# A change to a kernel

A Trainium2 kernel in Tile for eight cores. Each change is traced through the code before it is run; then its result is given, and at the end why.

## The inputs

From the reference program:

~~~python
kernel_name = 'mk_conv_preact_d1_conv_nchw128_13a5b9'
~~~

The reference program's inputs, by name, type and shape, before any split over the cores:

~~~text
x: bfloat16 [2, 128, 256, 256]
L0_conv_D: bfloat16 [1, 128]
L0_conv_A_re0: bfloat16 [128, 64]
L0_conv_A_im0: bfloat16 [128, 64]
L0_conv_C_re0: bfloat16 [2, 128, 64]
L0_conv_C_im0: bfloat16 [2, 128, 64]
L0_conv_log_dt0: bfloat16 [128]
L0_conv_A_re1: bfloat16 [128, 64]
L0_conv_A_im1: bfloat16 [128, 64]
L0_conv_C_re1: bfloat16 [2, 128, 64]
L0_conv_C_im1: bfloat16 [2, 128, 64]
L0_conv_log_dt1: bfloat16 [128]
~~~

## The kernel

This version passes the check below.

~~~python
import math
import concourse.bass as bass
from concourse import mybir
from concourse.kernels.custom_comms.operand import get_peer_info
from concourse.libnrt import PhysicalAddress, logical_to_physical_core_id
BF = mybir.dt.bfloat16
F32 = mybir.dt.float32
I32 = mybir.dt.int32
A = mybir.AluOpType
ACTF = mybir.ActivationFunctionType
MAGIC = float(1.5 * 2**23)
PI2 = 2.0 * math.pi
S = 3
NCH = 8
FIRST = (1, 1, 2)
def input_shard_spec():
    ch = ("core_a", "core_b", "hbm")
    spec = {"x": (None, ch, None, None), "L0_conv_D": (None, ch)}
    for k in "01":
        spec["L0_conv_A_re" + k] = (ch, None)
        spec["L0_conv_A_im" + k] = (ch, None)
        spec["L0_conv_C_re" + k] = (None, ch, None)
        spec["L0_conv_C_im" + k] = (None, ch, None)
        spec["L0_conv_log_dt" + k] = (ch,)
    return spec
def pieces(k):
    sizes = FIRST if k == 0 else (4,)
    lo = 0
    for n in sizes:
        yield lo, lo + n
        lo += n
def rev(ap, start, count):
    return bass.AP(ap.tensor, ap.offset + start * ap.ap[1][0], [list(ap.ap[0]), [-ap.ap[1][0], count]])
def bc(ap, dims):
    return bass.AP(ap.tensor, ap.offset, [list(ap.ap[0])] + [list(d) for d in dims])
def kernel(tc, ins, outs):
    nc = tc.nc
    out = outs[0]
    ins = {n: h[tuple(slice(None) for _ in h.shape)] for n, h in ins.items()}
    x = ins["x"]
    ov = out.rearrange("b c (p q) w -> p b c (q w)", p=128)
    xv = x.rearrange("b c (p q) w -> p b c (q w)", p=128)
    with (
        tc.sbuf_pool(name="const", bufs=1) as cp,
        tc.sbuf_pool(name="prep", bufs=1) as pp,
        tc.sbuf_pool(name="work", bufs=3) as wp,
        tc.tile_pool(name="scr", bufs=1, space=bass.MemoryType.DRAM) as dp,
        tc.psum_pool(name="psp", bufs=1) as psp,
        tc.psum_pool(name="pst", bufs=2) as pst,
        tc.psum_pool(name="psz", bufs=2) as psz,
        tc.psum_pool(name="psy", bufs=2) as psy,
    ):
        X = [cp.tile([128, 4, 512], BF, name=f"X{k}") for k in range(NCH)]
        O = [cp.tile([128, 4, 512], BF, name=f"O{k}") for k in range(NCH)]
        R = cp.tile([128, 7, S, 4, 512], BF, name="R")
        V_, S_, P_, G_ = nc.vector, nc.scalar, nc.tensor, nc.gpsimd
        order = tc.manual_schedule(
            engines={
                mybir.EngineType.PE,
                mybir.EngineType.DVE,
                mybir.EngineType.Activation,
                mybir.EngineType.SP,
                mybir.EngineType.Pool,
            }
        )
        order.__enter__()
        S_.preload_act_table(ACTF.Exp)
        ident = cp.tile([64, 64], BF, name="ident")
        li = cp.tile([128, 40], I32, name="li")
        G_.memset(ident[:], 0.0)
        G_.iota(li[:, 0:8], pattern=[[32, 8]], base=0, channel_multiplier=0)
        G_.iota(li[:, 8:40], pattern=[[1, 32]], base=0, channel_multiplier=0)
        G_.affine_select(
            out=ident[:], in_=ident[:], compare_op=A.not_equal, fill=1.0, base=0, pattern=[[-1, 64]], channel_multiplier=1
        )
        pA = cp.tile([16, 2, 2, 64], BF, name="pA")
        pC = cp.tile([32, 2, 2, 64], BF, name="pC")
        ldt = cp.tile([128, 2, 16], BF, name="ldt")
        Db = cp.tile([128, 16], BF, name="Db")
        def load_x(k):
            g, b = k // 2, k % 2
            nc.sync.dma_start(out=X[k][:], in_=xv[:, b, 4 * g : 4 * g + 4])
        for k in range(2):
            S_.dma_start(out=ldt[:, k], in_=ins[f"L0_conv_log_dt{k}"].partition_broadcast(128))
            nc.sync.dma_start(out=pA[:, 1, k], in_=ins[f"L0_conv_A_im{k}"])
            G_.dma_start(out=pC[:, 1, k], in_=ins[f"L0_conv_C_im{k}"].rearrange("d h n -> (d h) n"))
        for k in range(2):
            S_.dma_start(out=pA[:, 0, k], in_=ins[f"L0_conv_A_re{k}"])
            nc.sync.dma_start(out=pC[:, 0, k], in_=ins[f"L0_conv_C_re{k}"].rearrange("d h n -> (d h) n"))
        G_.dma_start(out=Db[:], in_=ins["L0_conv_D"].rearrange("o h -> (o h)").partition_broadcast(128))
        for k in range(5):
            load_x(k)
        L = cp.tile([128, 40], F32, name="L")
        V_.tensor_copy(L[:], li[:])
        phi = cp.tile([128, 5], F32, name="phi")
        for half, vals in enumerate(((0.25, 0.5, 0.25, 0.25, 0.0), (0.5, -0.25, 0.0, 0.25, 0.0))):
            for j, v in enumerate(vals):
                V_.memset(phi[64 * half : 64 * half + 64, j : j + 1], v)
        ones = cp.tile([128, 128], F32, name="ones")
        V_.memset(ones[:], 1.0 / 128.0)
        eps = cp.tile([128, 1], F32, name="eps")
        V_.memset(eps[:], 1e-5)
        PTA = pst.tile([128, 2, 4, 2, 4], F32, name="PTA", tag="tb")
        PTC = pst.tile([128, 4, 4, 2, 4], F32, name="PTC", tag="tb")
        halves = [slice(0, 64), slice(64, 128)]
        for rows in halves:
            for j in range(2):
                for k in range(2):
                    P_.matmul(PTA[rows, j, :, k, :], pA[:, j, k], ident[0:16, 0:16], start=True, stop=True)
        for rows in halves:
            for j in range(2):
                for k in range(2):
                    P_.matmul(PTC[rows, 2 * j : 2 * j + 2, :, k, :], pC[:, j, k], ident[0:32, 0:32], start=True, stop=True)
        dt = cp.tile([128, 32], F32, name="dt")
        S_.activation(
            dt[:].rearrange("p (g k h) -> p k g h", g=4, k=2), ldt[:].rearrange("p k (g h) -> p k g h", g=4), ACTF.Exp
        )
        PA = cp.tile([128, 2, 32], F32, name="PA")
        PC = cp.tile([128, 4, 32], F32, name="PC")
        ar = cp.tile([128, 32], F32, name="ar")
        at = cp.tile([128, 32], F32, name="at")
        V_.tensor_copy(PA[:], PTA[:].rearrange("p j g k h -> p j (g k h)"))
        V_.tensor_tensor(ar[:], PA[:, 0], dt[:], A.mult)
        XE = [pp.tile([128, 8, 40], F32, name=f"xe{g}") for g in range(4)]
        SB = [pp.tile([128, 192 if g == 0 else 128], F32, name=f"sb{g}") for g in range(4)]
        SV = [pp.tile([128, 8, 32], F32, name=f"sv{g}") for g in range(4)]
        E1 = cp.tile([128, 32], F32, name="E1")
        S_.activation(E1[:], ar[:], ACTF.Exp)
        def amplitudes(g):
            xl = XE[g]
            V_.tensor_tensor(xl[:], bc(ar[:, 8 * g :], [[1, 8], [0, 40]]), bc(L[:], [[0, 8], [1, 40]]), A.mult)
            S_.activation(xl[:], xl[:], ACTF.Exp)
        def phases(g):
            e8 = at[:, 8 * g :]
            n = 192 if g == 0 else 128
            ya = pp.tile([128, 8, 8], F32, name=f"ya{g}", tag="ya", bufs=2)
            ta = pp.tile([128, 192], F32, name=f"ta{g}", tag="ta", bufs=2)
            yb = pp.tile([128, 8, 32], F32, name=f"yb{g}", tag="yb", bufs=2)
            tv = yb[:].rearrange("p e b -> p (e b)")
            ra = pp.tile([128, 192], F32, name=f"ra{g}", tag="ra")
            rv = pp.tile([128, 256], F32, name=f"rv{g}", tag="rv")
            V_.tensor_tensor(ya[:], bc(e8, [[1, 8], [0, 8]]), bc(L[:], [[0, 8], [1, 8]]), A.mult)
            V_.tensor_tensor(yb[:], bc(e8, [[1, 8], [0, 32]]), bc(L[:, 8:40], [[0, 8], [1, 32]]), A.mult)
            V_.tensor_tensor(
                ta[:, 0:128].rearrange("p (v e a) -> p v e a", v=2, e=8),
                bc(ya[:], [[0, 2], [8, 8], [1, 8]]),
                bc(phi[:], [[1, 2], [0, 8], [0, 8]]),
                A.add,
            )
            if g == 0:
                V_.tensor_tensor(
                    ta[:, 128:192].rearrange("p (v e) -> p v e", v=2),
                    bc(at[:], [[0, 2], [1, 32]]),
                    bc(phi[:, 3:5], [[1, 2], [0, 32]]),
                    A.add,
                )
            V_.tensor_scalar(tv, tv, phi[:, 2:3], None, A.add)
            V_.tensor_scalar(ra[:, 0:n], ta[:, 0:n], MAGIC, MAGIC, A.add, A.subtract)
            V_.tensor_scalar(rv[:], tv, MAGIC, MAGIC, A.add, A.subtract)
            V_.tensor_tensor(ra[:, 0:n], ta[:, 0:n], ra[:, 0:n], A.subtract)
            V_.tensor_tensor(rv[:], tv, rv[:], A.subtract)
            S_.activation(SB[g][:], ra[:, 0:n], ACTF.Sin, scale=PI2)
            S_.activation(SV[g][:].rearrange("p e b -> p (e b)"), rv[:], ACTF.Sin, scale=PI2)
        V_.scalar_tensor_tensor(at[:], PA[:, 1], 1.0 / PI2, dt[:], A.mult, A.mult)
        amplitudes(0)
        S_.activation(PC[:], PTC[:].rearrange("p j g k h -> p j (g k h)"), ACTF.Copy)
        S_.preload_act_table(ACTF.Sin)
        def small(name, n=1):
            return cp.tile([128, n, 32], F32, name=name)
        sq, inv, wv, q1, q2, Gv = small("sq", 2), small("inv"), small("wv", 2), small("q1", 4), small("q2", 4), small("Gv", 4)
        G_.tensor_tensor(sq[:], PA[:], PA[:], A.mult)
        G_.tensor_tensor(inv[:, 0], sq[:, 0], sq[:, 1], A.add)
        phases(0)
        V_.reciprocal(inv[:], inv[:])
        G_.tensor_scalar(wv[:], PA[:], 2.0, None, A.mult)
        G_.tensor_tensor(wv[:], wv[:], bc(inv[:], [[0, 2], [1, 32]]), A.mult)
        G_.tensor_tensor(q1[:], PC[:], bc(wv[:, 0], [[0, 4], [1, 32]]), A.mult)
        G_.tensor_tensor(q2[:], PC[:], bc(wv[:, 1], [[0, 4], [1, 32]]), A.mult)
        G_.tensor_tensor(Gv[:, 0:2], q1[:, 0:2], q2[:, 2:4], A.add)
        G_.tensor_tensor(Gv[:, 2:4], q1[:, 2:4], q2[:, 0:2], A.subtract)
        def backwards(ap, n):
            return bass.AP(ap.tensor, ap.offset + n - 1, [list(ap.ap[0]), [-1, n]])
        ec, h1, h2 = small("ec", 2), small("h1", 4), small("h2", 4)
        K = small("K", 4)
        KS = {}
        def taps(g):
            xe, sb, sv = XE[g], SB[g], SV[g]
            if g == 0:
                V_.tensor_tensor(
                    ec[:], sb[:, 128:192].rearrange("p (v e) -> p v e", v=2), bc(E1[:], [[0, 2], [1, 32]]), A.mult
                )
            V_.tensor_tensor(
                sb[:, 0:128].rearrange("p (v e a) -> p v e a", v=2, e=8),
                sb[:, 0:128].rearrange("p (v e a) -> p v e a", v=2, e=8),
                bc(xe[:], [[0, 2], [40, 8], [1, 8]]),
                A.mult,
            )
            if g == 0:
                V_.tensor_scalar(ec[:, 0], ec[:, 0], 1.0, None, A.subtract)
                V_.tensor_tensor(h2[:], Gv[:], bc(ec[:, 1], [[0, 4], [1, 32]]), A.mult)
                V_.tensor_tensor(h1[:], Gv[:], bc(ec[:, 0], [[0, 4], [1, 32]]), A.mult)
            V_.tensor_tensor(sv[:], sv[:], xe[:, :, 8:40], A.mult)
            if g == 0:
                V_.tensor_tensor(K[:, 0:2], h1[:, 0:2], h2[:, 2:4], A.subtract)
                V_.tensor_tensor(K[:, 2:4], h1[:, 2:4], h2[:, 0:2], A.add)
            M = pp.tile([128, 2, 8, 8], F32, name=f"M{g}", tag="M", bufs=2)
            t = pp.tile([128, 2, 8, 8], F32, name=f"t{g}", tag="t", bufs=2)
            for c in range(2):
                for dst, part in ((M, 0), (t, 1)):
                    first, way = (7, -1) if c == 0 else (0, 1)
                    V_.tensor_tensor(
                        dst[:, c],
                        bc(K[:, 2 * part + c, 8 * g :], [[1, 8], [0, 8]]),
                        bc(sb[:, 64 * part + first :], [[8, 8], [way, 8]]),
                        A.mult,
                    )
            V_.tensor_tensor(M[:], M[:], t[:], A.add)
            kp = pst.tile([8, 8, 2, 32], F32, name=f"kp{g}", tag="tb")
            for e in range(8):
                P_.matmul(kp[:, e, 0], M[:, 0, e], backwards(sv[:, e], 32), start=True, stop=True)
                P_.matmul(kp[:, e, 1], M[:, 1, e], sv[:, e], start=True, stop=True)
            KS[g] = pp.tile([8, 8, 2, 32], BF, name=f"ks{g}", tag="ks", bufs=2)
            S_.activation(KS[g][:], kp[:], ACTF.Copy)
        T = {}
        taps(0)
        scr = dp.tile([8, 512], BF, name="scr")
        nc.sync.dma_start(out=scr[:].rearrange("e (c a b) -> a e c b", c=2, a=8), in_=KS[0][:])
        load_x(5)
        T[0] = cp.tile([128, 8, 258], BF, name="T0", tag="T", bufs=2)
        nc.sync.dma_start(
            out=T[0][:, :, 0:257], in_=bass.AP(scr[:].tensor, scr[:].offset, [[2, 128], [512, 8], [1, 257]])
        )
        for k in range(6, 8):
            load_x(k)
        sel = cp.tile([8, 2, 4, 64], BF, name="sel")
        G_.memset(sel[:], 0.0)
        G_.affine_select(
            out=sel[:],
            in_=sel[:],
            compare_op=A.not_equal,
            fill=1.0,
            base=0,
            pattern=[[32, 2], [1, 4], [-1, 64]],
            channel_multiplier=4,
        )
        spread = cp.tile([32, 4, 128], BF, name="spread")
        G_.memset(spread[:], 0.0)
        G_.affine_select(
            out=spread[:],
            in_=spread[:],
            compare_op=A.not_equal,
            fill=1.0,
            base=0,
            pattern=[[1, 4], [-1, 128]],
            channel_multiplier=4,
        )
        BW = {}
        def windows(g):
            k8 = pp.tile([64, 8, 8], BF, name=f"k8{g}", tag="k8", bufs=2)
            B = BW[g] = pp.tile([32, 8, 264], BF, name=f"B{g}", tag="B", bufs=2)
            T[g] = cp.tile([128, 8, 258], BF, name=f"T{g}", tag="T", bufs=2)
            def rows():
                kk = pst.tile([64, 8, 8], F32, name=f"kk{g}", tag="tb")
                for i in range(8):
                    c, j = divmod(i, 4)
                    P_.matmul(kk[:], sel[:, c, j], KS[g][:, :, c, 8 * j : 8 * j + 8], start=i == 0, stop=i == 7)
                S_.activation(k8[:], kk[:], ACTF.Copy)
            def shifts(lo):
                n = min(8, 33 - lo)
                sh = pst.tile([32, 8, 8, 8], F32, name=f"sh{g}_{lo}", tag="tb")
                for m in range(n):
                    P_.matmul(sh[:, m], ident[:, lo + m : lo + m + 32], k8[:], start=True, stop=True)
                S_.activation(
                    B[:, :, 8 * lo : 8 * (lo + n)].rearrange("p e (m j) -> p m e j", j=8), sh[:, 0:n], ACTF.Copy
                )
            def column(e):
                tp = pst.tile([128, 257], F32, name=f"tp{g}_{e}", tag="tb")
                for j in range(4):
                    P_.matmul(tp[:], spread[:, j], B[:, e, 2 * j : 2 * j + 257], start=j == 0, stop=j == 3)
                S_.activation(T[g][:, e, 0:257], tp[:], ACTF.Copy)
            return [rows] + [lambda lo=lo: shifts(lo) for lo in range(0, 33, 8)] + [
                lambda e=e: column(e) for e in (0, 4, 1, 5, 2, 6, 3, 7)
            ]
        XN = {}
        def stats(k):
            g = k // 2
            bs = wp.tile([128, 4, 6], F32, name=f"bs{k}", tag="bs")
            mv = wp.tile([128, 2], F32, name=f"mv{k}", tag="mv")
            st = wp.tile([128, 4], F32, name=f"st{k}", tag="st")
            sc = wp.tile([128, 2, 4], F32, name=f"sc{k}", tag="sc")
            XN[k] = wp.tile([128, 4, 512], BF, name=f"xn{k}", tag="xn", bufs=2)
            def total():
                V_.bn_aggr(mv[:], bs[:])
                V_.scalar_tensor_tensor(mv[:, 1:2], mv[:, 0:1], mv[:, 0:1], mv[:, 1:2], A.mult, A.add)
                sp = psp.tile([128, 2], F32, name=f"sp{k}", tag="sp")
                P_.matmul(sp[:], ones[:], mv[:], start=True, stop=True)
                V_.tensor_copy(st[:, 0:2], sp[:])
                V_.tensor_tensor(st[:, 2:3], st[:, 0:1], st[:, 0:1], A.mult)
                V_.tensor_tensor(st[:, 3:4], st[:, 1:2], st[:, 2:3], A.subtract)
                V_.tensor_scalar(st[:, 3:4], st[:, 3:4], 0.0, None, A.max)
                S_.activation(st[:, 3:4], st[:, 3:4], ACTF.Sqrt, bias=eps[:])
            def scales():
                V_.reciprocal(st[:, 1:2], st[:, 3:4])
                V_.scalar_tensor_tensor(st[:, 2:3], st[:, 0:1], -1.0, st[:, 1:2], A.mult, A.mult)
                d4 = Db[:, 4 * g : 4 * g + 4]
                V_.tensor_scalar(sc[:, 0], d4, st[:, 1:2], 1.0, A.mult, A.add)
                V_.tensor_scalar(sc[:, 1], d4, st[:, 2:3], None, A.mult)
                V_.tensor_scalar(XN[k][:], X[k][:], st[:, 1:2], st[:, 2:3], A.mult, A.add)
            def skip(c):
                lo, hi = sc[:, 0, c : c + 1], sc[:, 1, c : c + 1]
                if k == 0 or c % 2:
                    S_.activation(O[k][:, c], X[k][:, c], ACTF.Identity, bias=hi, scale=lo)
                else:
                    V_.tensor_scalar(O[k][:, c], X[k][:, c], lo, hi, A.mult, A.add)
            return (
                [lambda c=c: V_.bn_stats(bs[:, c], X[k][:, c]) for c in range(4)]
                + [total, scales]
                + [lambda c=c: skip(c) for c in range(4)]
            )
        def rows_pass(n):
            k, c = divmod(n, 4)
            t1, xi = T[k // 2][:, c], XN[k][:, c]
            z = psz.tile([128, 2, 256], F32, name=f"z{n}", tag="z")
            for cq in range(2):
                for rq in range(2):
                    lhs = bass.AP(xi.tensor, xi.offset + 256 * rq + cq, [list(xi.ap[0]), [2, 128]])
                    P_.matmul(z[:, cq], lhs, rev(t1, 255 + rq, 256), start=rq == 0, stop=rq == 1)
            zs = wp.tile([128, 2, 256], BF, name=f"zs{n}", tag="zs")
            S_.activation(zs[:], z[:], ACTF.Copy)
            return zs
        def columns_pass(n, zs):
            k, c = divmod(n, 4)
            t2 = T[k // 2][:, 4 + c]
            y = psy.tile([128, 2, 256], F32, name=f"y{n}", tag="y")
            for iq in range(2):
                for cq in range(2):
                    zi = zs[:, cq]
                    lhs = bass.AP(zi.tensor, zi.offset + iq, [list(zi.ap[0]), [2, 128]])
                    P_.matmul(y[:, iq], lhs, rev(t2, 255 + cq, 256), start=cq == 0, stop=cq == 1)
            V_.tensor_tensor(O[k][:, c], y[:].rearrange("p q w -> p (q w)"), O[k][:, c], A.add)
        S_.preload_act_table(ACTF.Sqrt)
        for step in stats(0):
            step()
        order.__exit__(None, None, None)
        def run(steps):
            for step in steps:
                step()
        def convs(k):
            for c in range(4):
                n = 4 * k + c
                columns_pass(n, rows_pass(n))
        for k in range(NCH):
            convs(k)
            if k == 0:
                run(stats(1))
                for g in range(1, 4):
                    amplitudes(g)
                phases(1)
            if k % 2 == 0 and k < 6:
                taps(k // 2 + 1)
                run(windows(k // 2 + 1))
            if k == 1:
                phases(2)
                phases(3)
            if 1 <= k + 1 < NCH and k > 0:
                run(stats(k + 1))
        nf = len(FIRST)
        with tc.collective(replica_groups=[list(range(8))], shared_outs=[R[:]], sems=7 * (S + nf - 1) + S) as cc:
            def rsem(r, k, i):
                return cc.sems[(r - 1) * (S + nf - 1) + (k % S if i == 0 else S + i - 1)]
            credit = cc.sems[7 * (S + nf - 1) :]
            for arm in tc.SwitchCoreId([mybir.EngineType.Pool, mybir.EngineType.SP], n=128):
                rank = arm.logical % 8
                base = arm.logical - rank
                def pa(r):
                    phys = logical_to_physical_core_id(base + r, arm.node_id_4, trn_type="TRN2")
                    return PhysicalAddress.from_phys(phys, node_id=arm.pa.node_id)
                if rank == 0:
                    cc.wait_entry_barrier(synchronizes=[R[:]])
                    for k in range(NCH):
                        b, g = k % 2, k // 2
                        s = k % S
                        for i, (lo, hi) in enumerate(pieces(k)):
                            nc.sync.dma_start(out=ov[:, b, 4 * g + lo : 4 * g + hi], in_=O[k][:, lo:hi])
                            for r in range(1, 8):
                                slot = R[:, r - 1, s, lo:hi]
                                n = get_peer_info(pa(r), arm.pa).peer_dma_mask.bit_count()
                                cc.wait_inc(rsem(r, k, i), n, acquire=[slot])
                                ch = 16 * r + 4 * g
                                nc.sync.dma_start(out=ov[:, b, ch + lo : ch + hi], in_=slot)
                        if k + S < NCH:
                            for r in range(1, 8):
                                to = get_peer_info(arm.pa, pa(r))
                                one = to.peer_dma_mask & -to.peer_dma_mask
                                cc.remote_sem_update(
                                    credit[s],
                                    pid=to.peer_pid,
                                    routing_id=to.peer_routing_id,
                                    dma_engine_mask=one,
                                    release=[R[:, r - 1, s]],
                                )
                else:
                    to = get_peer_info(arm.pa, pa(0))
                    for k in range(NCH):
                        s = k % S
                        if k >= S:
                            cc.wait_inc(credit[s], 1, block_collective=True)
                        for i, (lo, hi) in enumerate(pieces(k)):
                            cc.remote_dma(
                                R[:, rank - 1, s, lo:hi],
                                O[k][:, lo:hi],
                                remote_sem=rsem(rank, k, i),
                                pid=to.peer_pid,
                                routing_id=to.peer_routing_id,
                                dma_engine_mask=to.peer_dma_mask,
                            )
~~~

## The check

Each version is built for the chip and then run in the instruction-level simulator with its race detector on. The run must end, and the outputs must be finite and agree with the reference within bounds. A version can fail by a data race, a semaphore race, a deadlock, NaN or inf, wrong values, a read of memory that it has not written, or a refusal by the build. The simulator fills memory that was never written with NaN and refuses most reads of bytes that still belong to an earlier tile. Tile gives a tile its slot at its first write; tiles of one tag take their slots in the order in which the code first writes them, while other ready work may be reordered; a deadlock over slots is found when the kernel is built. The race detector takes semaphore waits and drains, with what follows from them, as order. Queue order serves between TensorE's matmuls and transposes, except in the row-tile case below; on another engine it does not order a compute instruction's write after an earlier compute instruction's read, whatever the distance. It also counts as data races, when nothing orders them, two engines on one PSUM bank and 32-partition quadrant, reads included; two matmuls from different row tiles of one tiling mode into one bank and quadrant; and two Pool instructions in which different Q7 cores both read or both write the same 16 partitions, the cores being counted from each operand's start partition. A wait on an engine's compute instruction covers its earlier compute instructions. Most reads of SBUF or PSUM bytes last written under another tensor's name are refused, padding included.

## Change 1, to the kernel above

~~~diff
--- before.py
+++ after.py
@@ -84,11 +84,12 @@
             S_.dma_start(out=ldt[:, k], in_=ins[f"L0_conv_log_dt{k}"].partition_broadcast(128))
             nc.sync.dma_start(out=pA[:, 1, k], in_=ins[f"L0_conv_A_im{k}"])
             G_.dma_start(out=pC[:, 1, k], in_=ins[f"L0_conv_C_im{k}"].rearrange("d h n -> (d h) n"))
-        for k in range(2):
-            S_.dma_start(out=pA[:, 0, k], in_=ins[f"L0_conv_A_re{k}"])
-            nc.sync.dma_start(out=pC[:, 0, k], in_=ins[f"L0_conv_C_re{k}"].rearrange("d h n -> (d h) n"))
+        for k, queue in enumerate((nc.sync, S_)):
+            queue.dma_start(out=pA[:, 0, k], in_=ins[f"L0_conv_A_re{k}"])
+        for k, queue in enumerate((nc.sync, S_)):
+            queue.dma_start(out=pC[:, 0, k], in_=ins[f"L0_conv_C_re{k}"].rearrange("d h n -> (d h) n"))
         G_.dma_start(out=Db[:], in_=ins["L0_conv_D"].rearrange("o h -> (o h)").partition_broadcast(128))
-        for k in range(5):
+        for k in range(6):
             load_x(k)
         L = cp.tile([128, 40], F32, name="L")
         V_.tensor_copy(L[:], li[:])
@@ -98,8 +99,6 @@
                 V_.memset(phi[64 * half : 64 * half + 64, j : j + 1], v)
         ones = cp.tile([128, 128], F32, name="ones")
         V_.memset(ones[:], 1.0 / 128.0)
-        eps = cp.tile([128, 1], F32, name="eps")
-        V_.memset(eps[:], 1e-5)
         PTA = pst.tile([128, 2, 4, 2, 4], F32, name="PTA", tag="tb")
         PTC = pst.tile([128, 4, 4, 2, 4], F32, name="PTC", tag="tb")
         halves = [slice(0, 64), slice(64, 128)]
@@ -163,17 +162,16 @@
             S_.activation(SV[g][:].rearrange("p e b -> p (e b)"), rv[:], ACTF.Sin, scale=PI2)
         V_.scalar_tensor_tensor(at[:], PA[:, 1], 1.0 / PI2, dt[:], A.mult, A.mult)
         amplitudes(0)
-        S_.activation(PC[:], PTC[:].rearrange("p j g k h -> p j (g k h)"), ACTF.Copy)
+        S_.activation(PC[:], PTC[:].rearrange("p j g k h -> p j (g k h)"), ACTF.Copy, scale=2.0)
         S_.preload_act_table(ACTF.Sin)
         def small(name, n=1):
             return cp.tile([128, n, 32], F32, name=name)
         sq, inv, wv, q1, q2, Gv = small("sq", 2), small("inv"), small("wv", 2), small("q1", 4), small("q2", 4), small("Gv", 4)
         G_.tensor_tensor(sq[:], PA[:], PA[:], A.mult)
         G_.tensor_tensor(inv[:, 0], sq[:, 0], sq[:, 1], A.add)
+        G_.tensor_scalar(inv[:], inv[:], -1.0, None, A.pow)
+        G_.tensor_tensor(wv[:], PA[:], bc(inv[:], [[0, 2], [1, 32]]), A.mult)
         phases(0)
-        V_.reciprocal(inv[:], inv[:])
-        G_.tensor_scalar(wv[:], PA[:], 2.0, None, A.mult)
-        G_.tensor_tensor(wv[:], wv[:], bc(inv[:], [[0, 2], [1, 32]]), A.mult)
         G_.tensor_tensor(q1[:], PC[:], bc(wv[:, 0], [[0, 4], [1, 32]]), A.mult)
         G_.tensor_tensor(q2[:], PC[:], bc(wv[:, 1], [[0, 4], [1, 32]]), A.mult)
         G_.tensor_tensor(Gv[:, 0:2], q1[:, 0:2], q2[:, 2:4], A.add)
@@ -225,13 +223,12 @@
         taps(0)
         scr = dp.tile([8, 512], BF, name="scr")
         nc.sync.dma_start(out=scr[:].rearrange("e (c a b) -> a e c b", c=2, a=8), in_=KS[0][:])
-        load_x(5)
+        load_x(6)
         T[0] = cp.tile([128, 8, 258], BF, name="T0", tag="T", bufs=2)
         nc.sync.dma_start(
             out=T[0][:, :, 0:257], in_=bass.AP(scr[:].tensor, scr[:].offset, [[2, 128], [512, 8], [1, 257]])
         )
-        for k in range(6, 8):
-            load_x(k)
+        load_x(7)
         sel = cp.tile([8, 2, 4, 64], BF, name="sel")
         G_.memset(sel[:], 0.0)
         G_.affine_select(
@@ -281,7 +278,7 @@
             return [rows] + [lambda lo=lo: shifts(lo) for lo in range(0, 33, 8)] + [
                 lambda e=e: column(e) for e in (0, 4, 1, 5, 2, 6, 3, 7)
             ]
-        XN = {}
+        XN, ends = {}, []
         def stats(k):
             g = k // 2
             bs = wp.tile([128, 4, 6], F32, name=f"bs{k}", tag="bs")
@@ -297,15 +294,27 @@
                 V_.tensor_copy(st[:, 0:2], sp[:])
                 V_.tensor_tensor(st[:, 2:3], st[:, 0:1], st[:, 0:1], A.mult)
                 V_.tensor_tensor(st[:, 3:4], st[:, 1:2], st[:, 2:3], A.subtract)
-                V_.tensor_scalar(st[:, 3:4], st[:, 3:4], 0.0, None, A.max)
-                S_.activation(st[:, 3:4], st[:, 3:4], ACTF.Sqrt, bias=eps[:])
+                V_.tensor_scalar(st[:, 3:4], st[:, 3:4], 0.0, 1e-5, A.max, A.add)
+            def root():
+                v, y, w = st[:, 3:4], st[:, 1:2], st[:, 2:3]
+                yi = y.bitcast(I32)
+                V_.tensor_scalar(yi, v.bitcast(I32), 1, None, A.logical_shift_right)
+                V_.tensor_scalar(yi, yi, -1, 0x5F3759DF, A.mult, A.add)
+                for _ in range(3):
+                    V_.scalar_tensor_tensor(w, y, v, y, A.mult, A.mult)
+                    V_.tensor_scalar(w, w, -0.5, 1.5, A.mult, A.add)
+                    V_.tensor_tensor(y, y, w, A.mult)
             def scales():
-                V_.reciprocal(st[:, 1:2], st[:, 3:4])
                 V_.scalar_tensor_tensor(st[:, 2:3], st[:, 0:1], -1.0, st[:, 1:2], A.mult, A.mult)
+                if k == 0:
+                    for c in range(4):
+                        last = V_.tensor_scalar(XN[k][:, c], X[k][:, c], st[:, 1:2], st[:, 2:3], A.mult, A.add)
+                    ends.append(last)
                 d4 = Db[:, 4 * g : 4 * g + 4]
                 V_.tensor_scalar(sc[:, 0], d4, st[:, 1:2], 1.0, A.mult, A.add)
                 V_.tensor_scalar(sc[:, 1], d4, st[:, 2:3], None, A.mult)
-                V_.tensor_scalar(XN[k][:], X[k][:], st[:, 1:2], st[:, 2:3], A.mult, A.add)
+                if k:
+                    V_.tensor_scalar(XN[k][:], X[k][:], st[:, 1:2], st[:, 2:3], A.mult, A.add)
             def skip(c):
                 lo, hi = sc[:, 0, c : c + 1], sc[:, 1, c : c + 1]
                 if k == 0 or c % 2:
@@ -314,7 +323,7 @@
                     V_.tensor_scalar(O[k][:, c], X[k][:, c], lo, hi, A.mult, A.add)
             return (
                 [lambda c=c: V_.bn_stats(bs[:, c], X[k][:, c]) for c in range(4)]
-                + [total, scales]
+                + [total, root, scales]
                 + [lambda c=c: skip(c) for c in range(4)]
             )
         def rows_pass(n):
@@ -338,7 +347,6 @@
                     lhs = bass.AP(zi.tensor, zi.offset + iq, [list(zi.ap[0]), [2, 128]])
                     P_.matmul(y[:, iq], lhs, rev(t2, 255 + cq, 256), start=cq == 0, stop=cq == 1)
             V_.tensor_tensor(O[k][:, c], y[:].rearrange("p q w -> p (q w)"), O[k][:, c], A.add)
-        S_.preload_act_table(ACTF.Sqrt)
         for step in stats(0):
             step()
         order.__exit__(None, None, None)
@@ -349,21 +357,19 @@
             for c in range(4):
                 n = 4 * k + c
                 columns_pass(n, rows_pass(n))
-        for k in range(NCH):
-            convs(k)
-            if k == 0:
-                run(stats(1))
-                for g in range(1, 4):
-                    amplitudes(g)
-                phases(1)
-            if k % 2 == 0 and k < 6:
-                taps(k // 2 + 1)
-                run(windows(k // 2 + 1))
-            if k == 1:
-                phases(2)
-                phases(3)
-            if 1 <= k + 1 < NCH and k > 0:
-                run(stats(k + 1))
+        with tc.issue_after(ends[0]):
+            for k in range(NCH):
+                convs(k)
+                if k == 0:
+                    for g in range(1, 4):
+                        amplitudes(g)
+                if k % 2 == 0 and k < 6:
+                    phases(k // 2 + 1)
+                    taps(k // 2 + 1)
+                if k + 1 < NCH:
+                    run(stats(k + 1))
+                if k % 2 == 0 and k < 6:
+                    run(windows(k // 2 + 1))
         nf = len(FIRST)
         with tc.collective(replica_groups=[list(range(8))], shared_outs=[R[:]], sems=7 * (S + nf - 1) + S) as cc:
             def rsem(r, k, i):
~~~

### Trace

**Step 1. The diff, hunk by hunk.**
- Loads: `pA[:, 0, k]` and `pC[:, 0, k]` go to `nc.sync` for k=0 and `S_` for k=1; the early `load_x` range is 6 instead of 5.
- The tile `eps` and its memset go.
- `PC` is copied out of `PTC` with `scale=2.0`.
- `inv` is formed by a Pool `A.pow`; `wv` becomes one Pool multiply, and `V_.reciprocal(inv[:], inv[:])` and the times-2 go.
- Later loads: `load_x(6)` before T0, `load_x(7)` after.
- `ends` is new; `total` ends in max then add; `root` is new, on `st` columns 1, 2, 3; `scales` loses its reciprocal and writes `XN[0]` in four pieces.
- `preload_act_table(ACTF.Sqrt)` goes.
- The main loop is reordered and wrapped in `tc.issue_after(ends[0])`.

**Step 2. Loads.** Does each piece land once? `enumerate((nc.sync, S_))` gives k=0 and k=1, so `pA[:, 0, 0]`, `pA[:, 0, 1]`, `pC[:, 0, 0]`, `pC[:, 0, 1]` are each written once, and the j=1 halves keep their lines. `load_x` runs for 0..5, then 6, then 7: eight tiles, each once. SP and ACT are both queues for plain copies, and no cast is involved. The SP queue's `scr` store waits for `KS[0]`; that needs the pA and pC loads issued before it. No cycle arises.

**Step 3. `eps`.** Its only reader was the `bias=eps[:]` of the Sqrt, which is gone too. The constant now enters as `0.0, 1e-5, A.max, A.add`, giving max(var,0)+1e-5, the quantity formerly under the root.

**Step 4. The factor 2.** Formerly Gv was PC times (2·PA/|A|²). Now PC carries the 2 and `wv` is PA/|A|². Does anything else read `PC`? Only `q1` and `q2` do. The Trainium skill's page on ScalarE activation LUTs gives ACTIVATE as func(scale·in+bias), so Copy with `scale=2.0` doubles. The algebra balances: q1 and q2 both carry one factor 2, and `Gv[:, 0:2]` and `Gv[:, 2:4]` combine them as before.

**Step 5. Pool `pow`.** `inv` is [128,1,32]; `inv[:, 0]` is written by the Pool add over all 32 columns, then the power reads and writes the same bytes in place. Both operands are in SBUF, starting at partition 0, so each Q7 core stays on its own 16 partitions. The base is re²+im², positive for nonzero A, and the exponent −1 gives the reciprocal. The later `wv` write has no earlier reader, and `bc(inv[:], [[0, 2], [1, 32]])` stays within 32 columns. Whether the builder accepts `A.pow` on Pool is not in the printed lines; the Trainium skill does not say. It remains a small residue.

In the manual order Pool now runs sq, inv, pow, wv, q1. q1 waits for `PC`, which ACT issues before the Sin table preload. ACT does not wait on Pool there, so nothing loops. The removed DVE reciprocal took away a Pool→DVE→Pool round trip and its waits only.

**Step 6. `total` and `root`, by hand.** After `total`: column 0 is the mean, column 1 the mean square, column 2 the squared mean, column 3 v. `root` overwrites columns 1 and 2. Are they still needed? Column 1 was last read by the subtract, column 2 likewise; both precede `root`. Every column read is first written: yi from column 3, w from y and v.

Take v=1.00001, bits about 0x3F800054. The shift gives 0x1FC0002A. The skill's page on DVE scalar operands says raw bits pass in bit-vector mode, so the shift is exact. Then times −1 plus 0x5F3759DF is fp32 arithmetic. Is that exact? No: values near 2^29 to 2^31 keep 24 bits, an error up to about a hundred units in the integer. The result is about 0x3F7759B5, i.e. 0.966; a hundred mantissa units is about 1e-5 relative. That only perturbs a starting guess.

Newton: w=y·v·y=0.934, then −0.5w+1.5=1.033, y=0.998; second trip error about 2e-6 to 5e-6; third trip at fp32 rounding. The worst seed error of 3.4% goes to 1.8e-3, 5e-6, then rounding. The positive floor 1e-5 keeps the exponent ordinary.

`scalar_tensor_tensor(w, y, v, y, A.mult, A.mult)` matches the printed form used on `mv`: in0, scalar pointer, in1. All operands start at partition 0 in SBUF, so no differing quadrants occur.

**Step 7. Order within `root`.** Each line depends on the previous through a [128,1] column. Queue order on DVE would not suffice for these, and no wait is hand-written. Tile derives read-after-write and write-after-read from accesses, and the bitcast views address the same `st` bytes with the same element width. For k=0 the manual schedule also fixes order, as it already does there for chains such as the `st` arithmetic. The internals of `bitcast` are not printed.

**Step 8. `scales`.** Column 1 is the reciprocal root directly, so `V_.reciprocal` is rightly gone; column 2 becomes −mean·rstd before its readers. For k=0 four slices [128,512] cover `XN[0]`; for others the single write stays. `sc` is written before `skip` in list order. `last` is bound by the c=3 instruction, and `ends` has one entry after `stats(0)` runs, before `ends[0]` is read.

**Step 9. ACT table.** Remaining functions are Exp, Sin, Copy and Identity. Sqrt is no longer used, so its preload serves nobody. Later Exp calls follow Sin; the skill's ScalarE page says the back end inserts the load needed.

**Step 10. The main loop.** Trips: k=0: convs(0), amplitudes 1..3, phases(1), taps(1), stats(1), windows(1). k=1: convs(1), stats(2). k=2: convs(2), phases(2), taps(2), stats(3), windows(2). k=3: convs(3), stats(4). k=4: convs(4), phases(3), taps(3), stats(5), windows(3). k=5: convs(5), stats(6). k=6: convs(6), stats(7). k=7: convs only. Does each stats(k) precede convs(k)? Yes for 1..7. T1 exists before convs(2), T2 before convs(4), T3 before convs(6). Each phases(g) follows `amplitudes(g)` or is independent of it, and taps(g) follows both.

**Step 11. Slots.** `xn` has 2: `xn2` reuses `xn0`'s slot after convs(0). `T` has 2: T2 takes T0's slot after convs(1), T3 takes T1's after convs(3). `tb` order: kp1, kk1, five sh1 tiles, eight tp1 tiles, kp2; each is drained by an ACT copy that needs no later `tb` tile. `sp` has 1 and is read straight after. `ra` and `rv` have 1; `ra1` waits for the Sin of `ra0`, and phases no longer run two in a row. `ks`, `k8`, `B` alternate over two slots, with windows(g) finishing before taps(g+2). No slot cycle appears.

**Step 12. `issue_after`.** Edges run from later DVE instructions back to `last`. `last` depends only on instructions traced before the block, so no cycle can form. The collective lies outside the block; its semaphores, counts and credits are untouched.

**Step 13. Weighing.** No ordering, slot or numeric fault was found. The riskiest new access is the int32 view of `st[:, 1:2]`; `V_.tensor_scalar(yi, v.bitcast(I32), 1, None, A.logical_shift_right)` writes it before any read, and three Newton trips absorb the rounded integer add. The residue is a builder refusal of Pool `pow` or of the integer forms. The forecast is a pass.

Verdict before the run: it passes the check (chance of passing: 83 in 100).

### Result

The version was refused by the build.

~~~text
AssertionError: tensor_scalar on nc.gpsimd: op0=pow and op1=bypass must each be one of bypass, add, subtract, mult, max, min, is_equal, is_gt, is_ge, is_le, is_lt, the Pool engine's TENSOR_SCALAR op set (neuron-cc: NCC_IXCG966 "Instruction engine check failed (Pool)"; a bit-vector op pair is a Vector-engine-only form there, NCC_IBIR766). not_equal and the bit-vector ops run on nc.vector.tensor_scalar; divide, pow, mod and abs_max on neither engine's tensor_scalar
~~~

## Trying a fix

The message refuses a Pool `tensor_scalar` with `op0=pow`, `op1=bypass`: the added `G_.tensor_scalar(inv[:], inv[:], -1.0, None, A.pow)`, whose acceptance steps 5 and 13 left open. Neither engine's `tensor_scalar` takes `pow` or `divide`, but `V_.reciprocal`, used on this tile before the change, can supply 1/(re²+im²) between the Pool add and the `wv` multiply. With that line alone mended, the build stopped at "'bass_rust.BassInstruction' object has no attribute 'name'". The likely source is `with tc.issue_after(ends[0])`: `last` holds what the engine call returned, and a dependency edge is recorded by an instruction's name. The repair has to hand over the instruction inside that return value, likely its `ins`. Unwrapping at `ends.append(last)` keeps the block and its edges.

~~~diff
--- before.py
+++ after.py
@@ -170,5 +170,5 @@
         G_.tensor_tensor(sq[:], PA[:], PA[:], A.mult)
         G_.tensor_tensor(inv[:, 0], sq[:, 0], sq[:, 1], A.add)
-        G_.tensor_scalar(inv[:], inv[:], -1.0, None, A.pow)
+        V_.reciprocal(inv[:], inv[:])
         G_.tensor_tensor(wv[:], PA[:], bc(inv[:], [[0, 2], [1, 32]]), A.mult)
         phases(0)
@@ -310,5 +310,5 @@
                     for c in range(4):
                         last = V_.tensor_scalar(XN[k][:, c], X[k][:, c], st[:, 1:2], st[:, 2:3], A.mult, A.add)
-                    ends.append(last)
+                    ends.append(last.ins)
                 d4 = Db[:, 4 * g : 4 * g + 4]
                 V_.tensor_scalar(sc[:, 0], d4, st[:, 1:2], 1.0, A.mult, A.add)
~~~

`V_.reciprocal` stood in the passing kernel. Vector now waits for the Pool add before `phases(0)`; that add needs only `PA`, written earlier by Vector, so no cycle forms. The factor 2 is still supplied once, in `PC`. The edges of `issue_after` lead back to an instruction traced before the block. The attribute `ins` is not confirmed by a printed line, and a fault in the int32 forms of `root` could still be hidden. A pass is likelier. Chance of passing: 80 in 100.

The patched version passed the check.

The pass confirms the two edits together, in the check's build and simulator; the patched version was not run on a chip. No printed run tests either edit alone or prints the second message that the try quotes. `ins` was a guess at left-out lines. The patch cures both faults. It gives up the Pool-only inverse, and Vector now waits for Pool before `phases(0)`; the reciprocal and `wv` could stand after that call, as before the change.

## Why change 1 failed

The rule is that legality of an ALU op goes by engine and instruction form together, and it comes from the message. It binds as the instruction is built, before any question of order or values. Before the change, `V_.reciprocal(inv[:], inv[:])` formed the inverse, and the one Pool `tensor_scalar`, on `wv`, used only `A.mult`, which is allowed.

The second fault has its own rule: `tc.issue_after` needs the instruction itself, while an engine call returns a wrapper around it. The try's quoted message and the pass with `last.ins` bear this out. The kernel had no `issue_after` before the change, so nothing there depended on that difference.

On a chip. The build refuses this version, so no program exists and nothing reaches a chip.

The trace in hindsight. Step 5 reached the line and left it open. It checked memory, partitions and the sign of the base, then wrote "Whether the builder accepts `A.pow` on Pool is not in the printed lines" and called it "a small residue".

The printed kernel gave a warning: its only Pool `tensor_scalar` was `G_.tensor_scalar(wv[:], PA[:], 2.0, None, A.mult)`, and no line used `A.pow` anywhere. That shows a first use of the op without proving it illegal; the set itself is only in the message.

Step 13 did name "a builder refusal of Pool `pow`", but chose the int32 view of `st[:, 1:2]` as the riskiest new access. That view is unchanged in the patched version, which passed. The printed numbers of step 6 recount correctly: 0x1FC0002A, 0x3F7759B5, 0.966, 0.934 and 0.998 hold.

Step 12 argued only about cycles and took the argument of `tc.issue_after(ends[0])` as it stood. It did not ask whether the value returned by `V_.tensor_scalar` is what `issue_after` takes. The patched version stores `last.ins` instead.

To carry over. When a change gives an instruction form on some engine, here `tensor_scalar` on `nc.gpsimd`, an ALU op the kernel has not used there, check that op against that engine's set for that form; and when it passes an engine call's return value to a scheduling helper, check whether the helper wants the instruction inside it, `.ins`.
